# A change to a kernel

A Trainium2 kernel in raw Bass. Each change is traced through the code before it is run; then its result is given, and at the end why.

## The inputs

From the reference program:

~~~python
kernel_name = 'mk_adj_resnorm_d2_adj_r2_90cfc2'
~~~

The reference program's inputs, by name, type and shape:

~~~text
x: float32 [4096, 128]
adj: float32 [4096, 4096]
L0_gnn_x2: float32 [4096, 128]
L0_gnn_eps1: float32 [1]
L0_gnn_eps2: float32 [1]
L0_gnn_W1: float32 [3, 128, 128]
L0_gnn_b1: float32 [3, 128]
L0_gnn_W2: float32 [3, 128, 128]
L0_gnn_b2: float32 [3, 128]
L0_gnn_Wm: float32 [128, 256]
L0_gnn_bm: float32 [128]
L1_gnn_gcn_w: float32 [128, 128]
L1_gnn_gcn_b: float32 [128]
L1_gnn_ln_g: float32 [128]
L1_gnn_ln_b: float32 [128]
L1_gnn_w_in: float32 [128, 512]
L1_gnn_conv_w: float32 [256, 4]
L1_gnn_conv_b: float32 [256]
L1_gnn_w_xp: float32 [256, 40]
L1_gnn_w_dt: float32 [8, 256]
L1_gnn_b_dt: float32 [256]
L1_gnn_A_log: float32 [256, 16]
L1_gnn_D_skip: float32 [256]
L1_gnn_w_out: float32 [256, 128]
~~~

## The kernel

This version passes the check below. Parts that the changes do not touch are left out, as marked.

~~~python
from contextlib import ExitStack
import concourse.bass as bass
from concourse import mybir
F32 = mybir.dt.float32
F32R = mybir.dt.float32r
ALU = mybir.AluOpType
ACT = mybir.ActivationFunctionType
P = 128
N = 4096
D = 128
TILE = 512
TILES = N // TILE
KB = N // P
CH = 4
CHUNKS = KB // CH
CHC = CH * TILE
Q = 4
GROUPS = TILE // 32
RG = TILE // P
LAYERS = 3
DI = 256
H = 2
S = 16
R = 8
TAPS = 4
EPS = 1e-5
def wait(eng, sem, value):
    if not isinstance(value, int) or value > 0:
        eng.wait_ge(sem, value)
AT = dict(pool_rs=2, pool_tail_rs=8, pool_dt=11, act_hn=5, act_hT=6, act_silu=9, act_bc=10,
          act_sp=11, act_exp=13, act_tail=11, dve_g=1, dve_bc=9, dve_sp=12, dve_gate=3, dve_tail=7, pe_tr=3,
          pe_z=6, pe_dbc=7, pe_dt=9, pe_turn=3, pe_out=5, act_B=-1, act_g=1, act_start=1, act_skip=2, act_y=7)
SUMS = ((), (), (), (), (), (0, 1), (2, 3), (4,), (5,), (6,), (7,), (8,), (9,), (10,), (11,), (12,), (13,))
LATE = ((14,), (15,))
FILL = (3, 4, 3, 0, 0, 0, 3, 10, 9)
CONV = (0, 0, 0, 0, 2, 1, 5, 0, 0, 0, 0, 0, 0, 0, 0, 0)
PLAN = (3, 2, 3, 2, 0, 1, 1, 0, 0, 3, 3, 5, 1, 3, 3, 2)
POOL = (1, 3, 5, 7, 9, 11, 13, 15)
SPREADS = (1, 0, 3, 2, 5, 4, 7, 6, 9, 8, 11, 10, 13, 12, 15, 14)
POOL_AFTER = 3
AHEAD = 2
def gnn_mamba(nc, x, adj, x2, eps1, eps2, W1, b1, W2, b2, Wm, bm, gcn_w, gcn_b, ln_g, ln_b, w_in, conv_w,
              conv_b, w_xp, w_dt, b_dt, A_log, D_skip, w_out, out):
    POOL_B = POOL
    ctx = ExitStack()
    with ctx:
        def sem(name):
            return ctx.enter_context(nc.semaphore(name))
        def sb(name, shape, dt=F32, stack=ctx):
            return stack.enter_context(nc.sbuf_tensor(name, shape, dt))
        adjT = nc.dram_tensor("adjT", ((TILES - 1) * CHUNKS * P, CHC), F32, kind="Internal").ap()
        mid = nc.dram_tensor("mid", (N, D), F32, kind="Internal").ap()
        ident = sb("ident", [P, P])
        neg_half = sb("neg_half", [P, RG])
        eps_ln = sb("eps_ln", [P, RG])
        zero = sb("zero", [P, 1])
        ones = sb("ones", [P, P])
        neg_one = sb("neg_one", [P, RG])
        gcn_w_sb = sb("gcn_w_sb", [P, D])
        gcn_b_sb = sb("gcn_b_sb", [P, D])
# ... lines 61 to 77 left out
        mv = sb("mv", [P, RG, 2])
        ve = sb("ve", [P, RG])
        rs = sb("rs", [P, RG])
        mr = sb("mr", [P, RG])
        nb = sb("nb", [P, RG])
        stats2 = sb("stats2", [P, RG, 6])
        mv2 = sb("mv2", [P, RG, 2])
        ve2 = sb("ve2", [P, RG])
        rs2 = sb("rs2", [P, RG])
        mr2 = sb("mr2", [P, RG])
        nb2 = sb("nb2", [P, RG])
# ... lines 89 to 91 left out
        A = ExitStack()
# ... lines 93 to 96 left out
        NROWS = 4
# ... lines 98 to 108 left out
        B = ExitStack()
        NADJ = 4
# ... lines 111 to 125 left out
        NDA, NPR, NHS = 4, 4, 4
        LAG = 4
# ... lines 128 to 137 left out
        B.close()
        yT = ctx.enter_context(nc.psum_tensor("yT", [P, 2 * TILE], F32))
        bank = [yT[:, 0:TILE], yT[:, TILE:]]
        bank += [ctx.enter_context(nc.psum_tensor(f"bank{i}", [P, TILE], F32)) for i in range(2, 8)]
        acc = [bank[0], bank[1]]
        lay = [bank[2], bank[3]]
        mrg = bank[4][:, :].rearrange("p (g d) -> p g d", g=RG)
        accB, M0, M1 = bank[7], bank[2], bank[3]
        BB = bank[6]
        CC = [bank[5]] * (S - 1) + [bank[4]]
        O = bank[4][:, :].rearrange("p (g d) -> p g d", g=RG)
        M0g = M0[:, :].rearrange("p (g d) -> p g d", g=RG)
        weights_in = sem("weights_in")
        consts_set = sem("consts_set")
        XP = 4
        x_in = [sem(f"x_in{k}") for k in range(2 * XP)]
        x_high, x_low = sem("x_high"), sem("x_low")
        weights_turned, weights_T_ready = sem("weights_turned"), sem("weights_T_ready")
        rows_in = [sem(f"rows_in{k}") for k in range(NROWS)]
# ... lines 157 to 170 left out
        w_taps_turned, w_taps_ready = sem("w_taps_turned"), sem("w_taps_ready")
        engines_through = sem("engines_through")
        x1_in = sem("x1_in")
        x1_tile_in = [sem(f"x1_tile_in{k}") for k in range(2)]
        adjT_in = [sem(f"adjT_in{k}") for k in range(NADJ)]
        adjT_multiplied = sem("adjT_multiplied")
        ax1_summed, ax1_ready = sem("ax1_summed"), sem("ax1_ready")
        gcn_product, gcn_relu = sem("gcn_product"), sem("gcn_relu")
        f_stats, f_mean_var, f_var_eps, f_inv_dev = sem("f_stats"), sem("f_mean_var"), sem("f_var_eps"), sem("f_inv_dev")
        f_mean_scaled, f_mean_negated, f_normed = sem("f_mean_scaled"), sem("f_mean_negated"), sem("f_normed")
        h_turned, history_kept, h_ready = sem("h_turned"), sem("history_kept"), sem("h_ready")
        conv_summed, z_product = sem("conv_summed"), sem("z_product")
        u_ready, gate_ready = sem("u_ready"), sem("gate_ready")
        bcdt_product, bcdt_high, bcdt_low = sem("bcdt_product"), sem("bcdt_high"), sem("bcdt_low")
        dt_product = sem("dt_product")
        sp_abs_relu = sem("sp_abs_relu")
        sp_exp, sp_one_plus, sp_log = sem("sp_exp"), sem("sp_one_plus"), sem("sp_log")
        sp_error, sp_corrected, dt_ready = sem("sp_error"), sem("sp_corrected"), sem("dt_ready")
        dtu_ready = sem("dtu_ready")
        B_spread, C_spread, B_copied = sem("B_spread"), sem("C_spread"), sem("B_copied")
        dA_ready, start_set = sem("dA_ready"), sem("start_set")
        dBu_by_dve, dBu_by_pool = sem("dBu_by_dve"), sem("dBu_by_pool")
        scanned, state_kept = sem("scanned"), sem("state_kept")
        C_multiplied, summed = sem("C_multiplied"), sem("summed")
        skip_ready, y_turned, y_ready = sem("skip_ready"), sem("y_turned"), sem("y_ready")
        y_gated, projected = sem("y_gated"), sem("projected")
        o_stats, o_mean_var, o_var_eps, o_inv_dev = sem("o_stats"), sem("o_mean_var"), sem("o_var_eps"), sem("o_inv_dev")
        o_mean_scaled, o_mean_negated, o_normed = sem("o_mean_scaled"), sem("o_mean_negated"), sem("o_normed")
        out_stored = sem("out_stored")
        zeroed, selectors_ready, w_dt_parts = sem("zeroed"), sem("selectors_ready"), sem("w_dt_parts")
        WLOADS = 32
        XB = KB // XP
        def nB(n):
            return sum(1 for k in POOL_B if k < n)
        NPB = len(POOL_B)
        NVB = S - NPB
        def dve_slot(n, par):
            return (n - nB(n) + NVB * par) % 2
        def pool_slot(n, par):
            return (nB(n) + NPB * par) % 2
        def dBu(n, par):
            return dBuP[pool_slot(n, par)] if n in POOL_B else dBuV[dve_slot(n, par)]
        def stage_a_over(eng):
            eng.wait_ge(engines_through, 3)
            eng.wait_ge(ax1_summed, 1)
        block = ctx.enter_context(nc.Block())
        def load_rows(eng, quads, it, c):
            for q in quads:
                src = adj[bass.ds(it * TILE, TILE), TILE * c + P * q:TILE * c + P * q + P].rearrange("(g i) c -> i g c", g=GROUPS)
                eng.dma_start(rows[c % NROWS][32 * q:32 * q + 32, :, :], src).then_inc(rows_in[c % NROWS], 16)
        @block.sync
        def _(sp):
            def load_x(part):
                tiles = slice(XB // CH * part, XB // CH * (part + 1))
                for k, src in enumerate((x, x2)):
                    sp.dma_start(xs[k][:, XB * part:XB * (part + 1), :].rearrange("p (t m) d -> p t (m d)", m=CH),
                                 src.rearrange("(t p m) d -> p t (m d)", p=P, m=CH)[:, tiles])\
                        .then_inc(x_in[2 * part + k], 16)
# ... lines 229 to 254 left out
            def load_adj(a, chunks):
                for c in chunks:
                    wait(sp, adjT_multiplied, CHUNKS * (a - 1) + c - NADJ + 1)
                    sp.dma_start(adjc[c % NADJ][:, :, :].rearrange("p m t -> p (m t)"),
                                 adjT[bass.ds(((a - 1) * CHUNKS + c) * P, P), :]).then_inc(adjT_in[c % NADJ], 16)
            def load_res(b, par):
                wait(sp, projected, b - 1)
                sp.dma_start(res[par][:, :, :], mid[bass.ds(b * TILE, TILE), :].rearrange("(g p) d -> p g d", g=RG))\
                    .then_inc(x1_tile_in[par], 16)
            def store(b):
                sp.wait_ge(o_normed, RG * (b + 1))
                sp.dma_start(out[bass.ds(b * TILE, TILE), :].rearrange("(g p) d -> p g d", g=RG), o_n[:, :, :])\
                    .then_inc(out_stored, 16)
            def window(b, par, tail, adj_):
                load_res(b, par)
                if adj_:
                    load_adj(b + 2, range(0, CHUNKS - 2))
                if tail:
                    store(b - 1)
                if adj_:
                    load_adj(b + 2, range(CHUNKS - 2, CHUNKS))
# ... lines 276 to 286 left out
        def _(pool):
            nc.gpsimd.memset(w_xp_sb[:, :, :], 0.0).then_inc(consts_set, 1)
            nc.gpsimd.memset(w_dt_sb[:, :], 0.0).then_inc(consts_set, 1)
            pool.wait_ge(consts_set, 2)
            loads = []
            def load(dst, src):
                loads.append(dst)
                pool.dma_start(dst, src).then_inc(weights_in, 16)
# ... lines 295 to 322 left out
            assert len(loads) == WLOADS, len(loads)
            nc.gpsimd.memset(ident[:, :], 0.0).then_inc(consts_set, 1)
            pool.wait_ge(consts_set, 3)
            nc.gpsimd.affine_select(out=ident[:, :], in_=ident[:, :], compare_op=ALU.not_equal, fill=1.0, base=0,
                                    pattern=[[-1, P]], channel_multiplier=1).then_inc(consts_set, 1)
            nc.gpsimd.memset(neg_half[:, :], -0.5).then_inc(consts_set, 1)
            nc.gpsimd.memset(eps_ln[:, :], EPS).then_inc(consts_set, 1)
            nc.gpsimd.memset(neg_one[:, :], -1.0).then_inc(consts_set, 1)
            nc.gpsimd.memset(zero[:, :], 0.0).then_inc(consts_set, 1)
            nc.gpsimd.memset(ones[:, :], 1.0).then_inc(consts_set, 1)
            pool.wait_ge(consts_set, 9)
            def load_res(it, par):
                pool.dma_start(res[par][:, :, :], x[bass.ds(it * TILE, TILE), :].rearrange("(g p) d -> p g d", g=RG))\
                    .then_inc(x_tile_in, 16)
            def norm(it):
                pool.wait_ge(a_mean_var, it + 1)
                nc.gpsimd.tensor_tensor(ve[:, :], mv[:, :, 1], eps_ln[:, :], ALU.add).then_inc(a_var_eps, 1)
                pool.wait_ge(a_var_eps, it + 1)
                nc.gpsimd.tensor_tensor(rs[:, :], ve[:, :], neg_half[:, :], ALU.pow).then_inc(a_inv_dev, 1)
                pool.wait_ge(x1_normed, it + 1)
                pool.dma_start(mid[bass.ds(it * TILE, TILE), :].rearrange("(g p) d -> p g d", g=RG), xn[:, :, :])\
# ... lines 344 to 349 left out
                norm(it)
                load_res(it + 1, 0)
            pool.wait_ge(chunk_multiplied, TILES * CHUNKS)
            nc.gpsimd.memset(state[:, :, :], 0.0).then_inc(zeroed, 1)
            nc.gpsimd.memset(hT[:, :], 0.0).then_inc(zeroed, 1)
            norm(TILES - 1)
            pool.wait_ge(x1_in, 16 * TILES)
            pool.sem_inc(engines_through, 1)
            def front_rs(a):
                pool.wait_ge(f_mean_var, a + 1)
                nc.gpsimd.tensor_tensor(ve[:, :], mv[:, :, 1], eps_ln[:, :], ALU.add).then_inc(f_var_eps, 1)
                pool.wait_ge(f_var_eps, a + 1)
                nc.gpsimd.tensor_tensor(rs[:, :], ve[:, :], neg_half[:, :], ALU.pow).then_inc(f_inv_dev, 1)
                pool.wait_ge(f_inv_dev, a + 1)
                nc.gpsimd.tensor_tensor(mr[:, :], mv[:, :, 0], rs[:, :], ALU.mult).then_inc(f_mean_scaled, 1)
                pool.wait_ge(f_mean_scaled, a + 1)
                nc.gpsimd.tensor_tensor(nb[:, :], mr[:, :], neg_one[:, :], ALU.mult).then_inc(f_mean_negated, 1)
            def front_dt(a, par, step):
                if step == 0:
                    pool.wait_ge(sp_error, a + 1)
                    nc.gpsimd.tensor_tensor(dt_[par][:, :, :], dt_[par][:, :, :], sp_a[:, :, :], ALU.subtract)\
                        .then_inc(sp_corrected, 1)
                elif step == 1:
                    pool.wait_ge(sp_corrected, a + 1)
                    nc.gpsimd.tensor_tensor(dt_[par][:, :, :], dt_[par][:, :, :], sp_r[:, :, :], ALU.add).then_inc(dt_ready, 1)
                else:
                    pool.wait_ge(dt_ready, a + 1)
                    nc.gpsimd.tensor_tensor(dtu[par][:, :, :], dt_[par][:, :, :], u[par][:, :, :], ALU.mult)\
                        .then_inc(dtu_ready, 1)
            def tail_rs(b):
                pool.wait_ge(o_mean_var, b + 1)
                nc.gpsimd.tensor_tensor(ve2[:, :], mv2[:, :, 1], eps_ln[:, :], ALU.add).then_inc(o_var_eps, 1)
                pool.wait_ge(o_var_eps, b + 1)
                nc.gpsimd.tensor_tensor(rs2[:, :], ve2[:, :], neg_half[:, :], ALU.pow).then_inc(o_inv_dev, 1)
                pool.wait_ge(o_inv_dev, b + 1)
                nc.gpsimd.tensor_tensor(mr2[:, :], mv2[:, :, 0], rs2[:, :], ALU.mult).then_inc(o_mean_scaled, 1)
                pool.wait_ge(o_mean_scaled, b + 1)
                nc.gpsimd.tensor_tensor(nb2[:, :], mr2[:, :], neg_one[:, :], ALU.mult).then_inc(o_mean_negated, 1)
            def window(b, par, tail, front):
                for n in range(S):
                    if n in POOL_B:
                        pool.wait_ge(B_copied, NPB * b + nB(n) + 1)
                        wait(pool, scanned, S * b + (n - POOL_AFTER if n >= POOL_AFTER else -1) + 1)
                        pool.wait_ge(dtu_ready, b + 1)
                        nc.gpsimd.tensor_tensor(dBu(n, par)[:, :, 1:], dtu[par][:, :, :],
                                                b_sb[pool_slot(n, par)][:, :].unsqueeze(1).to_broadcast([P, H, TILE]),
                                                ALU.mult).then_inc(dBu_by_pool, 1)
                    if front and n == AT['pool_rs']:
                        front_rs(b + 1)
                    if tail and n == AT['pool_tail_rs']:
                        tail_rs(b - 1)
                    if front and 0 <= n - AT['pool_dt'] < 3:
                        front_dt(b + 1, 1 - par, n - AT['pool_dt'])
            front_rs(0)
            stage_a_over(pool)
            for a in dA:
                nc.gpsimd.memset(a[:, :, 0:1], 0.0).then_inc(zeroed, 1)
            window(0, 0, False, True)
            window(1, 1, True, True)
            with pool.Fori(0, 2) as i:
                window(2 * i + 2, 0, True, True)
                window(2 * i + 3, 1, True, True)
            window(6, 0, True, True)
            window(7, 1, True, False)
            tail_rs(TILES - 1)
        @block.scalar
        def _(act):
# ... lines 417 to 419 left out
            def x_hi(part):
                blocks = slice(XB * part, XB * (part + 1))
                for k in range(2):
                    act.wait_ge(x_in[2 * part + k], 16)
                    nc.scalar.activation(xh[k][:, blocks, :], xs[k][:, blocks, :], ACT.Copy).then_inc(x_high, 1)
# ... lines 425 to 430 left out
            def first(it):
                for k in range(2):
                    act.wait_ge(ax_summed[k], it + 1)
                    nc.scalar.activation(hid[k][0][:, :], acc[k][:, :], ACT.Identity, scale=eps_sb[:, k:k + 1])\
                        .then_inc(layer_in[k], 1)
            def layer(it, l):
                for k in range(2):
                    act.wait_ge(layer_product, 2 * (LAYERS * it + l) + k + 1)
                    nc.scalar.activation(hid[k][l + 1][:, :], lay[k][:, :], ACT.Relu, bias=bias_sb[:, k, l:l + 1])\
                        .then_inc(layer_out, 1)
# ... lines 441 to 480 left out
            def front_ax(a):
                act.wait_ge(ax1_summed, a + 1)
                wait(act, gcn_product, a)
                nc.scalar.activation(axT[:, :], accB[:, :], ACT.Copy).then_inc(ax1_ready, 1)
            def front_relu(a):
                act.wait_ge(gcn_product, a + 1)
                wait(act, f_normed, RG * a)
                nc.scalar.activation(g[:, :, :], M0g, ACT.Relu).then_inc(gcn_relu, 1)
            def front_hn(a):
                act.wait_ge(f_mean_negated, a + 1)
                wait(act, h_turned, a)
                for q in range(RG):
                    nc.scalar.activation(hn[:, q, :], g[:, q, :], ACT.Identity, bias=nb[:, q:q + 1],
                                         scale=rs[:, q:q + 1]).then_inc(f_normed, 1)
            def front_hT(a):
                act.wait_ge(h_turned, a + 1)
                wait(act, z_product, H * a)
                nc.scalar.activation(hT[:, 0:TAPS - 1], hT[:, TILE:TILE + TAPS - 1], ACT.Copy).then_inc(history_kept, 1)
                act.wait_ge(history_kept, a + 1)
# ... lines 500 to 511 left out
            def front_bc(a, par):
                act.wait_ge(bcdt_product, a + 1)
                wait(act, C_spread, S * (a - 1))
                nc.scalar.activation(bc[par][:, :], M0[:, :], ACT.Copy).then_inc(bcdt_high, 1)
# ... lines 516 to 529 left out
            def skip_term(b, par):
                wait(act, summed, S * (b - 1) + 1)
                for h in range(H):
                    nc.scalar.activation(skip[:, h, :], u[par][:, h, :], ACT.Copy, scale=D_sb[:, h:h + 1])\
                        .then_inc(skip_ready, 1)
            def tail_copy(b):
                for h in range(H):
                    act.wait_ge(y_turned, H * b + h + 1)
                    if h == 0:
                        wait(act, projected, b)
                    nc.scalar.activation(y[:, h, :], bank[h], ACT.Copy).then_inc(y_ready, 1)
            def window(b, par, tail, front):
                for n in range(S + (0 if front else LAG)):
                    k = n - LAG
                    if k >= 0 or tail:
                        act.wait_ge(scanned, S * b + k + 1)
                        nc.scalar.activation(state[:, k % S, :], hs[k % NHS][:, :, TILE], ACT.Copy)\
                            .then_inc(state_kept, 1)
                    if n < S:
                        if n == 0:
                            act.wait_ge(dt_ready, b + 1)
                        wait(act, scanned, S * b + n - NDA + 1)
                        for h in range(H):
                            nc.scalar.activation(dA[n % NDA][:, h, 1:], dt_[par][:, h, :], ACT.Exp,
                                                 scale=A_sb[:, h, n:n + 1]).then_inc(dA_ready, 1)
                    first = n - AT['act_start']
                    for k in range(first, S if n == S - 1 else min(first + 1, S - 1)):
                        if not 0 <= k < S:
                            continue
                        same = [j for j in range(-S, k) if (j % S in POOL_B) == (k in POOL_B)]
                        wait(act, scanned, S * b + same[-2] + 1)
                        wait(act, state_kept, S * (b - 1) + k + 1)
                        nc.scalar.activation(dBu(k, par)[:, :, 0], state[:, k, :], ACT.Copy).then_inc(start_set, 1)
                    k = n - AT['act_B']
                    if k in POOL_B:
                        act.wait_ge(B_spread, S * b + SPREADS.index(k) + 1)
                        wait(act, dBu_by_pool, NPB * b + nB(k) - 1)
                        nc.scalar.activation(b_sb[(nB(k) + NPB * par) % 2][:, :], BB[:, :], ACT.Copy).then_inc(B_copied, 1)
                    if front:
                        if n == 0:
                            front_ax(b + 1)
                        if n == AT['act_g']:
                            front_relu(b + 1)
                        if n == AT['act_hn']:
                            front_hn(b + 1)
                        if n == AT['act_hT']:
                            front_hT(b + 1)
                        if n == AT['act_silu']:
                            front_silu(b + 1, 1 - par)
                        if n == AT['act_bc']:
                            front_bc(b + 1, 1 - par)
                        if n == AT['act_sp']:
                            front_sp(b + 1, 1 - par, 0)
                        if n == AT['act_exp']:
                            front_sp(b + 1, 1 - par, 1)
                    if n == AT['act_skip']:
                        skip_term(b, par)
                    if tail and n == AT['act_y']:
                        tail_copy(b - 1)
                    if tail and n == AT['act_tail']:
                        tail_norm(b - 1)
            def tail_norm(b):
                act.wait_ge(o_mean_negated, b + 1)
                wait(act, out_stored, 16 * b)
                for q in range(RG):
                    nc.scalar.activation(o_n[:, q, :], O[:, q, :], ACT.Identity, bias=nb2[:, q:q + 1],
                                         scale=rs2[:, q:q + 1]).then_inc(o_normed, 1)
            front_ax(0)
            front_relu(0)
            front_hn(0)
            front_hT(0)
            stage_a_over(act)
# ... lines 602 to 604 left out
            front_sp(0, 0, 1)
            window(0, 0, False, True)
            window(1, 1, True, True)
            with act.Fori(0, 2) as i:
                window(2 * i + 2, 0, True, True)
                window(2 * i + 3, 1, True, True)
            window(6, 0, True, True)
            window(7, 1, True, False)
            tail_copy(TILES - 1)
            tail_norm(TILES - 1)
        @block.vector
        def _(dve):
            def x_lo(part):
# ... lines 618 to 622 left out
            def transpose(it, c):
                n = CHUNKS * it + c
                dve.wait_ge(rows_in[c % NROWS], 16 * Q * (CHUNKS // NROWS * it + c // NROWS + 1))
                if isinstance(it, int) and it == TILES and c >= 2:
                    dve.wait_ge(chunk_multiplied, n - 1)
                else:
                    wait(dve, chunk_low, n - 1)
                    if not (isinstance(it, int) and it == 0):
                        dve.wait_ge(chunk_stored[c % 2], 16 * (CHUNKS // 2 * (it - 1) + c // 2 + 1))
                half = GROUPS // 2
                for j in range(2):
                    src = rows[c % NROWS][:, half * j:half * j + half, :]
                    dst = at[c % 2][:, :, 32 * half * j:32 * half * (j + 1)]
                    last = nc.vector.transpose(dst.rearrange("p m (g i) -> p g m i", i=32),
                                               src.rearrange("p g (i m) -> p g m i", i=32))
                last.then_inc(chunk_turned, 1)
# ... lines 639 to 644 left out
            def norm_stats(it):
# ... lines 646 to 649 left out
                dve.wait_ge(x_tile_in, 16 * it + 16)
                nc.vector.tensor_tensor(ysum[:, :, :], ysum[:, :, :], res[0][:, :, :], ALU.add).then_inc(x_added, 1)
                dve.wait_ge(x_added, it + 1)
                for q in range(RG):
# ... lines 654 to 682 left out
            for k in range(2):
                dve.wait_ge(weights_turned, 4 * (k + 1))
                nc.vector.tensor_copy(w_T[:, 4 * k:4 * k + 4, :].rearrange("p a b -> p (a b)"), bank[5 + k][:, :])\
                    .then_inc(weights_T_ready, 1)
            with dve.Fori(1, TILES) as it:
# ... lines 688 to 691 left out
            for h in range(H):
                dve.wait_ge(w_taps_turned, TAPS * (h + 1))
                nc.vector.tensor_copy(w_cv_sb[:, h, :, :].rearrange("p a b -> p (a b)"), bank[5 + h][:, :]).then_inc(w_taps_ready, 1)
            transpose(TILES, 2)
            norm_stats(TILES - 1)
# ... lines 697 to 702 left out
            def front_g(a):
                dve.wait_ge(gcn_relu, a + 1)
                for q in range(RG):
                    last = nc.vector.bn_stats(stats[:, q, :], g[:, q, :])
                last.then_inc(f_stats, 1)
                dve.wait_ge(f_stats, a + 1)
                nc.vector.tensor_copy(stat_in[:, :], stats[:, 0, 0:1])
                for q in range(RG):
                    last = nc.vector.bn_aggr(mv[:, q, :], stats[:, q, :])
                last.then_inc(f_mean_var, 1)
            def front_bclo(a, par):
                dve.wait_ge(bcdt_high, a + 1)
                low = slice(4 * S, P)
                nc.vector.tensor_tensor(bc[par][low, :], M0[low, :], bc[par][low, :], ALU.subtract).then_inc(bcdt_low, 1)
            def front_spd(a, par):
                dve.wait_ge(sp_log, a + 1)
                nc.vector.scalar_tensor_tensor(sp_a[:, :, :], dtu[par][:, :, :], -1.0, sp_a[:, :, :], ALU.add, ALU.subtract)\
                    .then_inc(sp_error, 1)
            def tail_gate(b, par):
                dve.wait_ge(summed, S * (b + 1))
                dve.wait_ge(gate_ready, 2 * b + 2)
                nc.vector.tensor_tensor(yg[:, :, :].rearrange("p q d -> p (q d)"), yT[:, :],
                                        sz[par][:, :, :].rearrange("p q d -> p (q d)"), ALU.mult).then_inc(y_gated, 1)
            def tail_stats(b, par):
                dve.wait_ge(projected, b + 1)
                for q in range(RG):
                    last = nc.vector.bn_stats(stats2[:, q, :], O[:, q, :])
                last.then_inc(o_stats, 1)
                dve.wait_ge(o_stats, b + 1)
                nc.vector.tensor_copy(stat_in[:, :], stats2[:, 0, 0:1])
                for q in range(RG):
                    last = nc.vector.bn_aggr(mv2[:, q, :], stats2[:, q, :])
                last.then_inc(o_mean_var, 1)
            def window(b, par, tail, front):
                for n in range(S + 2):
                    if n < S and n not in POOL_B:
                        dve.wait_ge(B_spread, S * b + SPREADS.index(n) + 1)
                        if n == 0:
                            dve.wait_ge(dtu_ready, b + 1)
                        wait(dve, scanned, S * b + n - 1)
                        nc.vector.tensor_tensor(dBuV[dve_slot(n, par)][:, :, 1:], dtu[par][:, :, :],
                                                BB[:, :].unsqueeze(1).to_broadcast([P, H, TILE]), ALU.mult)\
                            .then_inc(dBu_by_dve, 1)
                    k = n - 1
                    if 0 <= k < S:
                        dve.wait_ge(dA_ready, H * (S * b + k + 1))
                        if k in POOL_B:
                            dve.wait_ge(dBu_by_pool, NPB * b + nB(k) + 1)
                        else:
                            dve.wait_ge(dBu_by_dve, NVB * b + k - nB(k) + 1)
                        wait(dve, state_kept, S * b + k - NHS + 1)
                        wait(dve, C_multiplied, S * b + k - NHS + 1)
                        dve.wait_ge(start_set, S * b + k + 1)
                        flat = [a[:, :, :].rearrange("p h t -> p (h t)") for a in (hs[k % NHS], dA[k % NDA], dBu(k, par))]
                        nc.vector.tensor_tensor_scan(flat[0], flat[1], flat[2], zero[:, :], ALU.mult, ALU.add)\
                            .then_inc(scanned, 1)
                    k = n - 2
                    if k >= 0:
                        dve.wait_ge(C_spread, S * b + k + 1)
                        dve.wait_ge(scanned, S * b + k + 1)
                        wait(dve, summed, S * b + k - NPR + 1)
                        nc.vector.tensor_tensor(pr[k % NPR][:, :, :], hs[k % NHS][:, :, 1:],
                                                CC[k][:, :].unsqueeze(1).to_broadcast([P, H, TILE]), ALU.mult)\
                            .then_inc(C_multiplied, 1)
                    if front:
                        if n == AT['dve_g']:
                            front_g(b + 1)
                        if n == AT['dve_bc']:
                            front_bclo(b + 1, 1 - par)
                        if n == AT['dve_sp']:
                            front_spd(b + 1, 1 - par)
                    if tail:
                        if n == AT['dve_gate']:
                            tail_gate(b - 1, 1 - par)
                        if n == AT['dve_tail']:
                            tail_stats(b - 1, 1 - par)
            dve.wait_ge(w_dt_parts, 1)
            nc.vector.tensor_tensor(w_dtl[:, :], w_dt_sb[:, :], w_dth[:, :], ALU.subtract).then_inc(w_dt_parts, 1)
            front_g(0)
            stage_a_over(dve)
            front_bclo(0, 0)
            front_spd(0, 0)
            dve.wait_ge(sp_error, 1)
            nc.vector.tensor_tensor(dt_[0][:, :, :], dt_[0][:, :, :], sp_a[:, :, :], ALU.subtract).then_inc(sp_corrected, 1)
            dve.wait_ge(sp_corrected, 1)
            nc.vector.tensor_tensor(dt_[0][:, :, :], dt_[0][:, :, :], sp_r[:, :, :], ALU.add).then_inc(dt_ready, 1)
            dve.wait_ge(dt_ready, 1)
            nc.vector.tensor_tensor(dtu[0][:, :, :], dt_[0][:, :, :], u[0][:, :, :], ALU.mult).then_inc(dtu_ready, 1)
            dve.wait_ge(zeroed, 2 + NDA)
            window(0, 0, False, True)
# ... lines 793 to 801 left out
        def _(pe):
# ... lines 803 to 839 left out
            def weights():
# ... lines 841 to 845 left out
                for h in range(H):
                    nc.tensor.transpose(bank[7][:, P * h:P * h + P], w_in_sb[:, P * h:P * h + P], ident[:, :]).then_inc(w_in_turned, 1)
            def stage_a(it, mlp):
                for c in range(CHUNKS):
# ... lines 850 to 881 left out
            adj_tile0(range(LAYERS + 1, KB))
            def adj_blocks(a, b0, b1):
                for b in range(b0, b1):
                    c, m = b // CH, b % CH
                    if m == 0:
                        pe.wait_ge(adjT_in[c % NADJ], 16 * (CHUNKS // NADJ * (a - 1) + c // NADJ + 1))
                    if b == 0:
                        wait(pe, ax1_ready, a)
                    last = mm(accB[:, :], xm[:, b, :], adjc[c % NADJ][:, m, :], start=(b == 0), stop=(b == KB - 1))
                    if b == KB - 1:
                        last.then_inc(ax1_summed, 1)
                        pe.wait_ge(ax1_summed, a + 1)
                        pe.sem_inc(adjT_multiplied, 1)
                    elif m == CH - 1:
                        last.then_inc(adjT_multiplied, 1)
            def front_gcn(a):
                pe.wait_ge(ax1_ready, a + 1)
                wait(pe, sp_abs_relu, 4 * a)
                for q in range(RG):
                    mm(M0g[:, q, :], axT[:, P * q:P * q + P], gcn_w_sb[:, :], start=True, stop=False)
                    last = mm(M0g[:, q, :], ones[0:1, :], gcn_b_sb[0:1, :], start=False, stop=True)
                last.then_inc(gcn_product, 1)
            def front_tr(a):
                pe.wait_ge(f_normed, RG * (a + 1))
                for q in range(RG):
                    last = nc.tensor.transpose(M1[:, P * q:P * q + P], hn[:, q, :], ident[:, :])
                last.then_inc(h_turned, 1)
            def front_xc(a, j0, j1):
                for j in range(j0, j1):
                    h, k = j // TAPS, j % TAPS
                    if j == 0:
                        pe.wait_ge(h_ready, a + 1)
                        pe.wait_ge(gcn_relu, a + 1)
                    last = mm((M0, M1)[h][:, :], w_cv_sb[:, h, k, :], hT[:, k:k + TILE], start=(k == 0), stop=(k == TAPS - 1))
                    if k == TAPS - 1:
                        last.then_inc(conv_summed, 1)
            def front_z(a, h):
                m = (M0, M1)[h]
                pe.wait_ge(u_ready, H * a + h + 1)
                for j in range(2):
                    q = 2 * h + j
                    last = mm(m[:, DI * j:DI * j + DI], hT[:, TAPS - 1 + P * q:TAPS - 1 + P * q + P], w_in_sb[:, DI:],
                              start=True, stop=True)
                last.then_inc(z_product, 1)
            def front_dbc(a, par):
                pe.wait_ge(gate_ready, 2 * a + 2)
                pe.wait_ge(u_ready, H * (a + 1))
                for h in range(H):
                    last = mm(M0[:, :], w_xp_sb[:, h, :], u[par][:, h, :], start=(h == 0), stop=(h == 1))
                last.then_inc(bcdt_product, 1)
            def front_dtp(a, par):
                pe.wait_ge(bcdt_low, a + 1)
                for h, m in enumerate((M1, M0)):
                    mm(m[:, :], w_dth[:, P * h:P * h + P], bc[par][:, :], start=True, stop=False)
                    mm(m[:, :], w_dtl[:, P * h:P * h + P], bc[par][:, :], start=False, stop=True).then_inc(dt_product, 1)
            def spread_B(b, p, par):
                n = SPREADS[p]
                if p == 0:
                    pe.wait_ge(bcdt_low, b + 1)
                k, bb = (SPREADS[p - 1], b) if p else (SPREADS[-1], b - 1)
                if not (isinstance(bb, int) and bb < 0):
                    if k in POOL_B:
                        pe.wait_ge(B_copied, NPB * bb + nB(k) + 1)
                    else:
                        pe.wait_ge(dBu_by_dve, NVB * bb + k - nB(k) + 1)
                mm(BB[:, :], sel[:, n:n + 1].to_broadcast([P, P]), bc[par][:, :], start=True, stop=True).then_inc(B_spread, 1)
            def spread_C(b, n, par):
                if n == S - 1:
                    wait(pe, o_normed, RG * b)
                else:
                    wait(pe, C_multiplied, S * b + n if n else S * b - 1)
                mm(CC[n][:, :], sel[:, S + n:S + n + 1].to_broadcast([P, P]), bc[par][:, :], start=True, stop=True).then_inc(C_spread, 1)
            def add_turned(src, h, first=False, last=False):
                for q in range(RG):
                    m = mm(yT[:, DI * q + P * h:DI * q + P * h + P], src[:, h, P * q:P * q + P], ident[:, :], is_transpose=True,
                           start=first and h == 0 and q % 2 == 0, stop=last and h == 1 and q % 2 == 1)
                return m
            def sum_skip(b):
                pe.wait_ge(skip_ready, H * (b + 1))
                wait(pe, y_ready, H * b)
                for h in range(H):
                    add_turned(skip, h, first=True)
            def sum_state(b, n):
                pe.wait_ge(C_multiplied, S * b + n + 1)
                for h in range(H):
                    last = add_turned(pr[n % NPR], h, last=n == S - 1)
                last.then_inc(summed, 1)
            def tail_turn(b):
                pe.wait_ge(y_gated, b + 1)
                for h in range(H):
                    for q in range(RG):
                        last = nc.tensor.transpose(bank[h][:, P * q:P * q + P], yg[:, q, P * h:P * h + P], ident[:, :])
                    last.then_inc(y_turned, 1)
            def tail_out(b, par, groups):
                if groups[0] == 0:
                    pe.wait_ge(y_ready, H * (b + 1))
                    wait(pe, o_normed, RG * b)
                    pe.wait_ge(C_multiplied, S * (b + 1))
                    pe.wait_ge(x1_tile_in[par], 8 * (b - par) + 16)
                for q in groups:
                    mm(O[:, q, :], ident[:, :], res[par][:, q, :], start=True, stop=False)
                    for h in range(H):
                        last = mm(O[:, q, :], y[:, h, P * q:P * q + P], w_out_sb[:, h, :], start=False, stop=(h == 1))
                if groups[-1] == RG - 1:
                    last.then_inc(projected, 1)
            def window(b, par, tail, front, adj_):
                for n in range(S + 1):
                    if n + AHEAD < S:
                        spread_B(b, n + AHEAD, par)
                    elif front and n < S:
                        spread_B(b + 1, n + AHEAD - S, 1 - par)
                    if front:
                        if n == 0:
                            front_gcn(b + 1)
                        if n == AT['pe_tr']:
                            front_tr(b + 1)
                        front_xc(b + 1, sum(CONV[:n]), sum(CONV[:n + 1]))
                        if n == AT['pe_z']:
                            front_z(b + 1, 0)
                            front_z(b + 1, 1)
                        if n == AT['pe_dbc']:
                            front_dbc(b + 1, 1 - par)
                        if n == AT['pe_dt']:
                            front_dtp(b + 1, 1 - par)
                    if tail and 0 <= n - AT['pe_out'] < 2:
                        half = RG // 2 * (n - AT['pe_out'])
                        tail_out(b - 1, 1 - par, range(half, half + RG // 2))
                    if adj_ and n < S:
                        adj_blocks(b + 2, sum(PLAN[:n]), sum(PLAN[:n + 1]))
                    if n > 0:
                        spread_C(b, n - 1, par)
                    if tail and n < len(LATE):
                        for k in LATE[n]:
                            sum_state(b - 1, k)
                    if tail and n == AT['pe_turn']:
                        tail_turn(b - 1)
                    for k in SUMS[n]:
                        if k == 0:
                            sum_skip(b)
                        sum_state(b, k)
            pe.wait_ge(w_taps_ready, H)
            pe.wait_ge(w_dt_parts, 2)
            def fill(k):
                adj_blocks(1, sum(FILL[:k]), sum(FILL[:k + 1]))
            fill(0)
            front_gcn(0)
            fill(1)
            front_tr(0)
            fill(2)
            front_xc(0, 0, TAPS)
# ... lines 1032 to 1041 left out
            pe.wait_ge(selectors_ready, 4)
            for p in range(AHEAD):
                spread_B(0, p, 0)
            fill(8)
            window(0, 0, False, True, True)
            window(1, 1, True, True, True)
            with pe.Fori(0, 2) as i:
                window(2 * i + 2, 0, True, True, True)
                window(2 * i + 3, 1, True, True, True)
            window(6, 0, True, True, False)
            window(7, 1, True, False, False)
            for late in LATE:
                for k in late:
                    sum_state(TILES - 1, k)
            tail_turn(TILES - 1)
            tail_out(TILES - 1, 1, range(RG))
_INS = ['x', 'adj', 'L0_gnn_x2', 'L0_gnn_eps1', 'L0_gnn_eps2', 'L0_gnn_W1', 'L0_gnn_b1', 'L0_gnn_W2', 'L0_gnn_b2',
        'L0_gnn_Wm', 'L0_gnn_bm', 'L1_gnn_gcn_w', 'L1_gnn_gcn_b', 'L1_gnn_ln_g', 'L1_gnn_ln_b', 'L1_gnn_w_in',
        'L1_gnn_conv_w', 'L1_gnn_conv_b', 'L1_gnn_w_xp', 'L1_gnn_w_dt', 'L1_gnn_b_dt', 'L1_gnn_A_log',
        'L1_gnn_D_skip', 'L1_gnn_w_out']
def kernel(**inputs):
    import numpy as np
    import concourse.bacc as bacc
    from concourse import mybir as _mybir
    from concourse.bass_utils import run_bass_kernel_spmd
    nc = bacc.Bacc("TRN2", target_bir_lowering=False, num_devices=1)
    arrays, args = {}, []
    for name in _INS:
        a = np.ascontiguousarray(inputs[name])
        arrays[f"in_{name}"] = a
        args.append(nc.dram_tensor(f"in_{name}", a.shape, _mybir.dt.from_np(a.dtype), kind="ExternalInput").ap())
    out = nc.dram_tensor("out", (4096, 128), _mybir.dt.float32, kind="ExternalOutput").ap()
# ... lines 1074 to 1077 left out
~~~

## The check

Each version is built for the chip and then run in the instruction-level simulator with its race detector on. The run must end, and the outputs must be finite and agree with the reference within bounds. A version can fail by a data race, a semaphore race, a deadlock, NaN or inf, wrong values, a read of memory that it has not written, or a refusal by the build. The simulator fills memory that was never written with NaN and refuses most reads of bytes that still belong to an earlier tile.

## Change 1, to the kernel above

~~~diff
--- before.py
+++ after.py
@@ -27,18 +27,19 @@
 def wait(eng, sem, value):
     if not isinstance(value, int) or value > 0:
         eng.wait_ge(sem, value)
-AT = dict(pool_rs=2, pool_tail_rs=8, pool_dt=11, act_hn=5, act_hT=6, act_silu=9, act_bc=10,
-          act_sp=11, act_exp=13, act_tail=11, dve_g=1, dve_bc=9, dve_sp=12, dve_gate=3, dve_tail=7, pe_tr=3,
-          pe_z=6, pe_dbc=7, pe_dt=9, pe_turn=3, pe_out=5, act_B=-1, act_g=1, act_start=1, act_skip=2, act_y=7)
-SUMS = ((), (), (), (), (), (0, 1), (2, 3), (4,), (5,), (6,), (7,), (8,), (9,), (10,), (11,), (12,), (13,))
-LATE = ((14,), (15,))
+AT = dict(pool_rs=2, pool_tail_rs=12, pool_dt=13, act_hn=4, act_hT=5, act_silu=9, act_bc=11,
+          act_sp=12, act_exp=13, act_tail=14, dve_g=1, dve_bc=9, dve_sp=12, dve_gate=1, dve_tail=11, pe_tr=3,
+          pe_z=7, pe_dbc=8, pe_dt=10, pe_turn=2, pe_out=9, act_B=-1, act_g=1, act_start=1, act_skip=2, act_y=5)
 FILL = (3, 4, 3, 0, 0, 0, 3, 10, 9)
-CONV = (0, 0, 0, 0, 2, 1, 5, 0, 0, 0, 0, 0, 0, 0, 0, 0)
-PLAN = (3, 2, 3, 2, 0, 1, 1, 0, 0, 3, 3, 5, 1, 3, 3, 2)
+CONV = (0, 0, 0, 0, 3, 3, 2, 0, 0, 0, 0, 0, 0, 0, 0, 0)
+PLAN = (1, 4, 3, 2, 0, 0, 1, 1, 1, 2, 0, 3, 3, 3, 4, 4)
+C_IN_O = (1, 3, 5)
 POOL = (1, 3, 5, 7, 9, 11, 13, 15)
 SPREADS = (1, 0, 3, 2, 5, 4, 7, 6, 9, 8, 11, 10, 13, 12, 15, 14)
 POOL_AFTER = 3
 AHEAD = 2
+SUM_AFTER = 3
+LATE = (S - 2, S - 1)
 def gnn_mamba(nc, x, adj, x2, eps1, eps2, W1, b1, W2, b2, Wm, bm, gcn_w, gcn_b, ln_g, ln_b, w_in, conv_w,
               conv_b, w_xp, w_dt, b_dt, A_log, D_skip, w_out, out):
     POOL_B = POOL
@@ -144,7 +145,7 @@
         mrg = bank[4][:, :].rearrange("p (g d) -> p g d", g=RG)
         accB, M0, M1 = bank[7], bank[2], bank[3]
         BB = bank[6]
-        CC = [bank[5]] * (S - 1) + [bank[4]]
+        CC = [bank[4] if n in C_IN_O else bank[5] for n in range(S)]
         O = bank[4][:, :].rearrange("p (g d) -> p g d", g=RG)
         M0g = M0[:, :].rearrange("p (g d) -> p g d", g=RG)
         weights_in = sem("weights_in")
@@ -177,7 +178,7 @@
         ax1_summed, ax1_ready = sem("ax1_summed"), sem("ax1_ready")
         gcn_product, gcn_relu = sem("gcn_product"), sem("gcn_relu")
         f_stats, f_mean_var, f_var_eps, f_inv_dev = sem("f_stats"), sem("f_mean_var"), sem("f_var_eps"), sem("f_inv_dev")
-        f_mean_scaled, f_mean_negated, f_normed = sem("f_mean_scaled"), sem("f_mean_negated"), sem("f_normed")
+        f_mean_scaled, f_normed = sem("f_mean_scaled"), sem("f_normed")
         h_turned, history_kept, h_ready = sem("h_turned"), sem("history_kept"), sem("h_ready")
         conv_summed, z_product = sem("conv_summed"), sem("z_product")
         u_ready, gate_ready = sem("u_ready"), sem("gate_ready")
@@ -195,7 +196,7 @@
         skip_ready, y_turned, y_ready = sem("skip_ready"), sem("y_turned"), sem("y_ready")
         y_gated, projected = sem("y_gated"), sem("projected")
         o_stats, o_mean_var, o_var_eps, o_inv_dev = sem("o_stats"), sem("o_mean_var"), sem("o_var_eps"), sem("o_inv_dev")
-        o_mean_scaled, o_mean_negated, o_normed = sem("o_mean_scaled"), sem("o_mean_negated"), sem("o_normed")
+        o_mean_scaled, o_normed = sem("o_mean_scaled"), sem("o_normed")
         out_stored = sem("out_stored")
         zeroed, selectors_ready, w_dt_parts = sem("zeroed"), sem("selectors_ready"), sem("w_dt_parts")
         WLOADS = 32
@@ -356,14 +357,10 @@
             pool.wait_ge(x1_in, 16 * TILES)
             pool.sem_inc(engines_through, 1)
             def front_rs(a):
-                pool.wait_ge(f_mean_var, a + 1)
-                nc.gpsimd.tensor_tensor(ve[:, :], mv[:, :, 1], eps_ln[:, :], ALU.add).then_inc(f_var_eps, 1)
                 pool.wait_ge(f_var_eps, a + 1)
                 nc.gpsimd.tensor_tensor(rs[:, :], ve[:, :], neg_half[:, :], ALU.pow).then_inc(f_inv_dev, 1)
                 pool.wait_ge(f_inv_dev, a + 1)
-                nc.gpsimd.tensor_tensor(mr[:, :], mv[:, :, 0], rs[:, :], ALU.mult).then_inc(f_mean_scaled, 1)
-                pool.wait_ge(f_mean_scaled, a + 1)
-                nc.gpsimd.tensor_tensor(nb[:, :], mr[:, :], neg_one[:, :], ALU.mult).then_inc(f_mean_negated, 1)
+                nc.gpsimd.tensor_tensor(nb[:, :], mr[:, :], rs[:, :], ALU.mult).then_inc(f_mean_scaled, 1)
             def front_dt(a, par, step):
                 if step == 0:
                     pool.wait_ge(sp_error, a + 1)
@@ -377,14 +374,10 @@
                     nc.gpsimd.tensor_tensor(dtu[par][:, :, :], dt_[par][:, :, :], u[par][:, :, :], ALU.mult)\
                         .then_inc(dtu_ready, 1)
             def tail_rs(b):
-                pool.wait_ge(o_mean_var, b + 1)
-                nc.gpsimd.tensor_tensor(ve2[:, :], mv2[:, :, 1], eps_ln[:, :], ALU.add).then_inc(o_var_eps, 1)
                 pool.wait_ge(o_var_eps, b + 1)
                 nc.gpsimd.tensor_tensor(rs2[:, :], ve2[:, :], neg_half[:, :], ALU.pow).then_inc(o_inv_dev, 1)
                 pool.wait_ge(o_inv_dev, b + 1)
-                nc.gpsimd.tensor_tensor(mr2[:, :], mv2[:, :, 0], rs2[:, :], ALU.mult).then_inc(o_mean_scaled, 1)
-                pool.wait_ge(o_mean_scaled, b + 1)
-                nc.gpsimd.tensor_tensor(nb2[:, :], mr2[:, :], neg_one[:, :], ALU.mult).then_inc(o_mean_negated, 1)
+                nc.gpsimd.tensor_tensor(nb2[:, :], mr2[:, :], rs2[:, :], ALU.mult).then_inc(o_mean_scaled, 1)
             def window(b, par, tail, front):
                 for n in range(S):
                     if n in POOL_B:
@@ -487,7 +480,7 @@
                 wait(act, f_normed, RG * a)
                 nc.scalar.activation(g[:, :, :], M0g, ACT.Relu).then_inc(gcn_relu, 1)
             def front_hn(a):
-                act.wait_ge(f_mean_negated, a + 1)
+                act.wait_ge(f_mean_scaled, a + 1)
                 wait(act, h_turned, a)
                 for q in range(RG):
                     nc.scalar.activation(hn[:, q, :], g[:, q, :], ACT.Identity, bias=nb[:, q:q + 1],
@@ -589,7 +582,7 @@
                     if tail and n == AT['act_tail']:
                         tail_norm(b - 1)
             def tail_norm(b):
-                act.wait_ge(o_mean_negated, b + 1)
+                act.wait_ge(o_mean_scaled, b + 1)
                 wait(act, out_stored, 16 * b)
                 for q in range(RG):
                     nc.scalar.activation(o_n[:, q, :], O[:, q, :], ACT.Identity, bias=nb2[:, q:q + 1],
@@ -710,6 +703,9 @@
                 for q in range(RG):
                     last = nc.vector.bn_aggr(mv[:, q, :], stats[:, q, :])
                 last.then_inc(f_mean_var, 1)
+                dve.wait_ge(f_mean_var, a + 1)
+                nc.vector.tensor_scalar(mr[:, :], mv[:, :, 0], -1.0, 0.0, ALU.mult, ALU.add)
+                nc.vector.tensor_scalar(ve[:, :], mv[:, :, 1], EPS, 0.0, ALU.add, ALU.add).then_inc(f_var_eps, 1)
             def front_bclo(a, par):
                 dve.wait_ge(bcdt_high, a + 1)
                 low = slice(4 * S, P)
@@ -733,6 +729,9 @@
                 for q in range(RG):
                     last = nc.vector.bn_aggr(mv2[:, q, :], stats2[:, q, :])
                 last.then_inc(o_mean_var, 1)
+                dve.wait_ge(o_mean_var, b + 1)
+                nc.vector.tensor_scalar(mr2[:, :], mv2[:, :, 0], -1.0, 0.0, ALU.mult, ALU.add)
+                nc.vector.tensor_scalar(ve2[:, :], mv2[:, :, 1], EPS, 0.0, ALU.add, ALU.add).then_inc(o_var_eps, 1)
             def window(b, par, tail, front):
                 for n in range(S + 2):
                     if n < S and n not in POOL_B:
@@ -946,10 +945,13 @@
                         pe.wait_ge(dBu_by_dve, NVB * bb + k - nB(k) + 1)
                 mm(BB[:, :], sel[:, n:n + 1].to_broadcast([P, P]), bc[par][:, :], start=True, stop=True).then_inc(B_spread, 1)
             def spread_C(b, n, par):
-                if n == S - 1:
-                    wait(pe, o_normed, RG * b)
+                before = [k for k in range(n) if (k in C_IN_O) == (n in C_IN_O)]
+                if before:
+                    pe.wait_ge(C_multiplied, S * b + before[-1] + 1)
+                elif n in C_IN_O:
+                    wait(pe, o_normed, RG * (b - 1))
                 else:
-                    wait(pe, C_multiplied, S * b + n if n else S * b - 1)
+                    wait(pe, C_multiplied, S * b)
                 mm(CC[n][:, :], sel[:, S + n:S + n + 1].to_broadcast([P, P]), bc[par][:, :], start=True, stop=True).then_inc(C_spread, 1)
             def add_turned(src, h, first=False, last=False):
                 for q in range(RG):
@@ -972,11 +974,12 @@
                     for q in range(RG):
                         last = nc.tensor.transpose(bank[h][:, P * q:P * q + P], yg[:, q, P * h:P * h + P], ident[:, :])
                     last.then_inc(y_turned, 1)
-            def tail_out(b, par, groups):
+            def tail_out(b, par, groups, then):
                 if groups[0] == 0:
                     pe.wait_ge(y_ready, H * (b + 1))
                     wait(pe, o_normed, RG * b)
-                    pe.wait_ge(C_multiplied, S * (b + 1))
+                    if then:
+                        pe.wait_ge(C_multiplied, S * (b + 1) + C_IN_O[-1] + 1)
                     pe.wait_ge(x1_tile_in[par], 8 * (b - par) + 16)
                 for q in groups:
                     mm(O[:, q, :], ident[:, :], res[par][:, q, :], start=True, stop=False)
@@ -986,13 +989,21 @@
                     last.then_inc(projected, 1)
             def window(b, par, tail, front, adj_):
                 for n in range(S + 1):
-                    if n + AHEAD < S:
-                        spread_B(b, n + AHEAD, par)
-                    elif front and n < S:
-                        spread_B(b + 1, n + AHEAD - S, 1 - par)
+                    if tail and n == 0:
+                        for k in LATE:
+                            sum_state(b - 1, k)
+                    if front and n == 0:
+                        front_gcn(b + 1)
+                    if n == SUM_AFTER:
+                        sum_skip(b)
+                    if n >= SUM_AFTER:
+                        sum_state(b, n - SUM_AFTER)
+                    if tail and 0 <= n - AT['pe_out'] < 2:
+                        half = RG // 2 * (n - AT['pe_out'])
+                        tail_out(b - 1, 1 - par, range(half, half + RG // 2), True)
+                    if adj_ and n < S:
+                        adj_blocks(b + 2, sum(PLAN[:n]), sum(PLAN[:n + 1]))
                     if front:
-                        if n == 0:
-                            front_gcn(b + 1)
                         if n == AT['pe_tr']:
                             front_tr(b + 1)
                         front_xc(b + 1, sum(CONV[:n]), sum(CONV[:n + 1]))
@@ -1003,22 +1014,14 @@
                             front_dbc(b + 1, 1 - par)
                         if n == AT['pe_dt']:
                             front_dtp(b + 1, 1 - par)
-                    if tail and 0 <= n - AT['pe_out'] < 2:
-                        half = RG // 2 * (n - AT['pe_out'])
-                        tail_out(b - 1, 1 - par, range(half, half + RG // 2))
-                    if adj_ and n < S:
-                        adj_blocks(b + 2, sum(PLAN[:n]), sum(PLAN[:n + 1]))
+                    if tail and n == AT['pe_turn']:
+                        tail_turn(b - 1)
+                    if n + AHEAD < S:
+                        spread_B(b, n + AHEAD, par)
+                    elif front and n < S:
+                        spread_B(b + 1, n + AHEAD - S, 1 - par)
                     if n > 0:
                         spread_C(b, n - 1, par)
-                    if tail and n < len(LATE):
-                        for k in LATE[n]:
-                            sum_state(b - 1, k)
-                    if tail and n == AT['pe_turn']:
-                        tail_turn(b - 1)
-                    for k in SUMS[n]:
-                        if k == 0:
-                            sum_skip(b)
-                        sum_state(b, k)
             pe.wait_ge(w_taps_ready, H)
             pe.wait_ge(w_dt_parts, 2)
             def fill(k):
@@ -1050,11 +1053,10 @@
                 window(2 * i + 3, 1, True, True, True)
             window(6, 0, True, True, False)
             window(7, 1, True, False, False)
-            for late in LATE:
-                for k in late:
-                    sum_state(TILES - 1, k)
+            for k in LATE:
+                sum_state(TILES - 1, k)
             tail_turn(TILES - 1)
-            tail_out(TILES - 1, 1, range(RG))
+            tail_out(TILES - 1, 1, range(RG), False)
 _INS = ['x', 'adj', 'L0_gnn_x2', 'L0_gnn_eps1', 'L0_gnn_eps2', 'L0_gnn_W1', 'L0_gnn_b1', 'L0_gnn_W2', 'L0_gnn_b2',
         'L0_gnn_Wm', 'L0_gnn_bm', 'L1_gnn_gcn_w', 'L1_gnn_gcn_b', 'L1_gnn_ln_g', 'L1_gnn_ln_b', 'L1_gnn_w_in',
         'L1_gnn_conv_w', 'L1_gnn_conv_b', 'L1_gnn_w_xp', 'L1_gnn_w_dt', 'L1_gnn_b_dt', 'L1_gnn_A_log',
~~~

### Trace

1. The diff, in its order.
 - `AT`, `CONV` and `PLAN` get new step numbers; `SUMS` goes, `C_IN_O = (1, 3, 5)` and `SUM_AFTER = 3` arrive, and `LATE` becomes the flat `(14, 15)`.
 - `CC`: states 1, 3, 5 spread into bank 4 (shared with `O`), the others into bank 5.
 - `f_mean_negated` and `o_mean_negated` are removed.
 - Pool `front_rs`/`tail_rs`: `ve`, `mr` no longer written there; `nb = mr * rs` increments `f_mean_scaled`/`o_mean_scaled`.
 - Scalar `front_hn`/`tail_norm` wait on those.
 - Vector `front_g`/`tail_stats` write `mr`, `ve` (and `mr2`, `ve2`) and increment `f_var_eps`/`o_var_eps`.
 - `spread_C`: new waits per bank. `tail_out`: new argument `then`.
 - PE `window`: reordered; sums first, spreads last. Epilogue uses the flat `LATE`.

2. Constants. `CONV` sums to 3+3+2 = 8 = H*TAPS. `PLAN` sums to 1+4+3+2+0+0+1+1+1+2+0+3+3+3+4+4 = 32 = KB. Sums: steps 3..16 call `sum_state(b, 0..13)`, and 14 and 15 come from `LATE` at step 0 of the next window or in the epilogue. All 16 are covered, in order, with `sum_skip` first and `last` on state 15. `LATE` uses S, defined above it. These counts agree.

3. Is `mr` safe, given that its write carries no increment? Vector writes `mr`, then `ve` with `.then_inc(f_var_eps, 1)`. The Trainium skill's page on PSUM states that the Vector queue is strict FIFO, and the Vector page says that an unheld next instruction can start early but its 8-stage pipe is in order; `bn_aggr` with only the last one incremented uses the same form. The reader of `mr` on Pool sits still further on, behind a wait on `f_inv_dev`. Both new instructions read `mv` after `dve.wait_ge(f_mean_var, a + 1)`. Operands are fp32 in SBUF with fp32 immediates, legal for `tensor_scalar`. The value is -mean*rs, which is what `nb` held before.

4. Can Vector overwrite `mr`/`ve` while Pool still reads them? `front_g(a+1)` waits `gcn_relu`; `front_relu(a+1)` waits `f_normed` at RG*(a+1); `front_hn(a)` waits `f_mean_scaled`, incremented by the last Pool reader. For the tail, `tail_stats(b+1)` waits `projected`, whose `tail_out(b+1)` waits `o_normed` at RG*(b+1), after `o_mean_scaled`. Both chains hold. The handover from stage A's `norm` passes through partly unprinted lines (`norm_apply`, `adj_tile0`), so it is not judged.

5. Bank 4 shared by `O` and C. `spread_C(b, 1)` waits `o_normed` at RG*(b-1), so `tail_norm(b-2)` has finished with `O`. `spread_C(b, 3)` waits `C_multiplied` at S*b+2, and state 5 waits S*b+4. `tail_out(b-1)`, run in window b at steps 9 and 10, waits `S * (b - 1 + 1) + 6`, so state 5 is read before `O` is written. The epilogue `tail_out(7, ..., False)` drops that wait, but `tail_out(6)` in window 7 already waited 16*7+6 on the same queue. Bank 5: state 0 waits S*b, state 2 waits S*b+1, state 6 waits S*b+5, state 15 waits S*b+15. No overlap remains.

6. The `pr` slots: Vector's multiply by C of state 4 waits `summed` at S*b+1, given by `sum_state(b, 0)` at PE step 3, which needs only `C_spread` of state 0 from PE step 1. `LATE` at step 0 needs `C_multiplied` of the previous window only. This closes, provided that PE reaches and passes step 3.

7. Does PE pass step 3? In window 1 (b = 1, tail and front both True) the order at n = 3 is: `if n == SUM_AFTER: sum_skip(b)`, then `sum_state(1, 0)`, then `adj_blocks`, and only then `if n == AT['pe_tr']: front_tr(b + 1)`, with `pe_tr=3`.
 `sum_skip(1)` waits `skip_ready` at 4 and `wait(pe, y_ready, H * b)`, that is `y_ready` >= 2.
 `y_ready` is incremented in `tail_copy` alone among the printed lines. `tail_copy(0)` gives the first two, and it is called in Scalar's window 1 at `n == AT['act_y']`, now 5.

8. Does Scalar reach `tail_copy(0)`? Inside its iteration n = 5 the `if front:` block stands above the tail block. That block holds `if n == AT['act_hT']: front_hT(b + 1)`, and `act_hT` is now 5 too. So `front_hT(2)` is issued before `tail_copy(0)` on the same in-order queue. Its first line is `act.wait_ge(h_turned, a + 1)`, that is `h_turned` >= 3.
 `h_turned` is incremented once by each `front_tr`: `front_tr(0)` in the prologue, `front_tr(1)` in window 0, `front_tr(2)` in window 1. The third is the one PE issues at n = 3, behind `sum_skip(1)`.

9. Could something else break this circle? PE holds at `y_ready` >= 2 with `front_tr(2)` behind it; Scalar holds at `h_turned` >= 3 with `tail_copy(0)` behind it. `tail_turn(0)` at PE step 2 has run, so `y_turned` is not the obstacle. `wait` skips only non-positive integers, and 2 is positive. In window 0, b = 0 makes the `y_ready` wait vanish, so window 0 is not caught. Before the change, `sum_skip` ran at step 5, after `front_tr` at step 3, so the circle was open there. Reordering within an engine does not help: the Trainium skill lets PE pull only LDWEIGHTS ahead of matmuls, and here the sequencer is held at a wait instruction.

10. Do both engines get that far? `skip_ready` at 4 comes from `skip_term(1)` at Scalar step 2, which waits `summed` at 1. Scalar's earlier steps need B spreads: at n = 4, state 5 needs `SPREADS.index(5)` = 4, so `B_spread` 16+5, issued at PE step 2. `front_hn(2)` at n = 4 depends on `front_gcn(2)` at PE step 0 and on Vector and Pool at early steps. Scans up to the second are reachable. Scalar therefore arrives at `front_hT(2)` and PE at `sum_skip(1)`; whichever arrives first, both stay.

11. Weighing. The memory handovers traced on the new Vector writes and on bank 4 close. The crossed waits of steps 7 to 9 are certain on every schedule and occur in the second window, before any output row tile is stored. No race or wrong value was found that comes before them. The forecast is a hang with PE and Scalar waiting on each other, and the other engines stopping behind them.

Verdict before the run: it deadlocks (chance of passing: 4 in 100).

### Result

The version deadlocked.

~~~text
DeadlockException: Deadlock detected!
simulate(): machine quiescent with 40 timeline(s) still parked — deadlock:
  core 0 I-1704: parked on SemWait { wait: SyncWait { sync_type: semaphore, id: 164, ant_name: Some("h_turned"), wait_mode: sem_ge_imm, wait_value: Some(3), wait_reg: None }, receive_overhead_ns: 4 }
  core 0 I-3404: parked on SemWait { wait: SyncWait { sync_type: semaphore, id: 183, ant_name: Some("B_spread"), wait_mode: sem_ge_imm, wait_value: Some(22), wait_reg: None }, receive_overhead_ns: 11 }
  core 0 I-388: parked on SemWait { wait: SyncWait { sync_type: semaphore, id: 204, ant_name: Some("o_normed"), wait_mode: sem_ge_imm, wait_value: Some(4), wait_reg: None }, receive_overhead_ns: 0 }
  core 0 I-5667: parked on SemWait { wait: SyncWait { sync_type: semaphore, id: 196, ant_name: Some("y_ready"), wait_mode: sem_ge_imm, wait_value: Some(2), wait_reg: None }, receive_overhead_ns: 29 }
~~~

## Trying a fix

Steps 7 to 9 found this: I-5667 is PE's `sum_skip(1)` at `y_ready` >= 2, and I-1704 is Scalar's `front_hT(2)` at `h_turned` >= 3. The repair must issue `tail_copy(0)` before `front_hT(2)`; `act_y=4` does so after `front_hn(2)`.

~~~diff
--- before.py
+++ after.py
@@ -30,5 +30,5 @@
 AT = dict(pool_rs=2, pool_tail_rs=12, pool_dt=13, act_hn=4, act_hT=5, act_silu=9, act_bc=11,
           act_sp=12, act_exp=13, act_tail=14, dve_g=1, dve_bc=9, dve_sp=12, dve_gate=1, dve_tail=11, pe_tr=3,
-          pe_z=7, pe_dbc=8, pe_dt=10, pe_turn=2, pe_out=9, act_B=-1, act_g=1, act_start=1, act_skip=2, act_y=5)
+          pe_z=7, pe_dbc=8, pe_dt=10, pe_turn=2, pe_out=9, act_B=-1, act_g=1, act_start=1, act_skip=2, act_y=4)
 FILL = (3, 4, 3, 0, 0, 0, 3, 10, 9)
 CONV = (0, 0, 0, 0, 3, 3, 2, 0, 0, 0, 0, 0, 0, 0, 0, 0)
~~~

At Scalar step 4, `tail_copy(b - 1)` needs only `tail_turn(b - 1)` from PE step 2 and an older `projected`. PE then passes `sum_skip(b)` and issues `front_tr(b + 1)`, which releases `front_hT(b + 1)`. The later crossings traced, among them PE step 14 with the store and `tail_norm`, close. The risk is a second fault in the later windows or in left-out lines, such as `front_silu`, that the early hang hid. Chance of passing: 86 in 100.

The patched version passed the check.

The pass confirms that Scalar passes `front_hT(2)` and that no second fault showed in later windows; it does not test each later crossing alone, and the patched version was not run on a chip. `act_y=4` cures the fault without removing a wait. It gives up only the chosen place of `tail_copy`, now one step earlier. The word "must" in the try is too strong: moving PE's `front_tr(b + 1)` ahead of `sum_skip(b)` in its step would open the circle too.

## Why change 1 failed

The rule comes from the code: a wait holds everything behind it on that engine's queue, so two queues must not each keep, behind a wait for the other, the increment that the other's wait still needs. Before the change, PE issued `front_tr` two steps ahead of `sum_skip`. A chip would hang too; the Trainium skill's page on debugging hangs lists unsatisfiable semaphore waits as a cause.

The trace in hindsight. The forecast before the first run was right, and steps 7 to 9 decided it.

Step 6 is false in "which needs only `C_spread` of state 0": `sum_state(b, 0)` waits for `C_multiplied` at S*b+1 and stands behind `sum_skip(b)`, which waits for `skip_ready` and, where its value is positive, `y_ready`. Step 7 supplies that.

Step 3 credits the Vector page with "its 8-stage pipe is in order"; that page says instead that the automatic `DRAIN` after every Vector op does not make a same-engine read-after-write safe. The printed wait on `f_mean_var` covers the reads of `mv`.

The deadlock does not test all of steps 3 to 5; the patched version keeps those lines and passed. Step 4 left the stage A handover open, and its left-out lines are still not judged by reading.

To carry over. When a change moves calls between steps on two in-order queues, list for each moved wait the call that satisfies it, and check what stands ahead of that call, including the order of blocks within one step when two step numbers become equal. Follow the waits found there in the same way, and see that none needs an increment that stands behind the moved wait.
